# A change to a kernel

A Trainium2 kernel in raw Bass. Each change is traced through the code before it is run; then its result is given, and at the end why.

## The inputs

From the reference program:

~~~python
kernel_name = 'mk_dlrm_tower_d1_rec_r8_4e91fe'
~~~

The reference program's inputs, by name, type and shape:

~~~text
dense_ctx: float32 [512, 16]
ids: int32 [512, 39]
tbl_0: float32 [125000, 16]
tbl_1: float32 [1250, 16]
tbl_2: float32 [1000, 16]
tbl_3: float32 [1000, 16]
tbl_4: float32 [1250, 16]
tbl_5: float32 [12500, 16]
tbl_6: float32 [12500, 16]
tbl_7: float32 [1250, 16]
tbl_8: float32 [1000, 16]
tbl_9: float32 [1250, 16]
tbl_10: float32 [1000, 16]
tbl_11: float32 [1000, 16]
tbl_12: float32 [1000, 16]
tbl_13: float32 [12500, 16]
tbl_14: float32 [12500, 16]
tbl_15: float32 [1000, 16]
tbl_16: float32 [1000, 16]
tbl_17: float32 [1250, 16]
tbl_18: float32 [12500, 16]
tbl_19: float32 [125000, 16]
tbl_20: float32 [1250, 16]
tbl_21: float32 [1250, 16]
tbl_22: float32 [12500, 16]
tbl_23: float32 [12500, 16]
tbl_24: float32 [125000, 16]
tbl_25: float32 [1000, 16]
tbl_26: float32 [1000, 16]
tbl_27: float32 [1250, 16]
tbl_28: float32 [12500, 16]
tbl_29: float32 [125000, 16]
tbl_30: float32 [1250, 16]
tbl_31: float32 [1250, 16]
tbl_32: float32 [12500, 16]
tbl_33: float32 [125000, 16]
tbl_34: float32 [125000, 16]
tbl_35: float32 [12500, 16]
tbl_36: float32 [125000, 16]
tbl_37: float32 [125000, 16]
tbl_38: float32 [1000, 16]
W_top1: float32 [400, 512]
b_top1: float32 [512]
W_top2: float32 [512, 256]
b_top2: float32 [256]
W_top3: float32 [256, 1]
L0_rec_w0: float32 [1521, 128]
L0_rec_w1: float32 [4992, 128]
L0_rec_w2: float32 [4992, 128]
L0_rec_b0: float32 [128]
L0_rec_b1: float32 [128]
L0_rec_b2: float32 [128]
~~~

## The kernel

This version passes the check below.

~~~python
from contextlib import ExitStack
import concourse.bass as bass
from concourse import mybir
ALU = mybir.AluOpType
ACT = mybir.ActivationFunctionType
F32 = mybir.dt.float32
F32R = mybir.dt.float32r
I32 = mybir.dt.int32
AX_X = mybir.AxisListType.X
P = 128
BATCH = 512
FIELDS = 39
EMB = 16
UNITS = 128
LAYERS = 3
TILE_B = 32
TILES = BATCH // TILE_B
N = TILE_B * EMB
GROUP = P // TILE_B
GROUPS = -(-FIELDS // GROUP)
LAST_GROUP = FIELDS - GROUP * (GROUPS - 1)
SHIFTS = FIELDS // 2 + 1
PER_STEP = 3
STEPS0 = -(-SHIFTS // PER_STEP)
SHIFT_OF = [[PER_STEP * k + j + 1 for j in range(PER_STEP)] for k in range(STEPS0 - 1)] + [[SHIFTS - 1, 0]]
WIDE = PER_STEP * FIELDS
NARROW = 2 * FIELDS
XT_ROWS = FIELDS + SHIFTS - 1
CH = 3
CHUNKS = FIELDS // CH
SPLIT_IN = [1 if c % 3 == 2 else 2 for c in range(CHUNKS)]
SPLIT = [CH * c + r for c in range(CHUNKS) for r in range(SPLIT_IN[c])]
WHOLE = [m for m in range(FIELDS) if m not in SPLIT]
ZSLOTS = 3
USLOTS = 4
ZSTEPS = 2 * CHUNKS
UNITS_BEFORE = [sum((SPLIT_IN * 2)[:s]) for s in range(ZSTEPS + 1)]
USTEPS = UNITS_BEFORE[-1]
NORMS = LAYERS * TILES
TOP1, TOP2 = 512, 256
DENSE = 16
def build(nc, ids_in, base_in, table, xt, dense_t, w0a, w0b, ws_in, wf_in, b0, b1, b2,
          wt1, bt1, wt2, bt2, wt3, out):
    ctx = ExitStack()
    with ctx:
        def sb(name, shape, dt=F32):
            return ctx.enter_context(nc.sbuf_tensor(name, shape, dt))
        def pb(name):
            return ctx.enter_context(nc.psum_tensor(name, [P, N], F32))
        def sem(name):
            return ctx.enter_context(nc.semaphore(name))
        ids_sb = sb("ids_sb", [P, TILES * GROUPS], I32)
        base_sb = sb("base_sb", [P, GROUPS], I32)
        rows_of = sb("rows_of", [P, GROUPS], I32)
        gathered = sb("gathered", [P, GROUPS, EMB])
        x3 = sb("x3", [WIDE, N])
        xr = sb("xr", [WIDE, STEPS0, N])
        z0 = xr
        xb = sb("xb", [P, FIELDS, N])
        z = sb("z", [P, ZSLOTS, CH, N])
        zh = sb("zh", [P, USLOTS, N], F32R)
        zl = sb("zl", [P, USLOTS, N], F32R)
        w0_sb = sb("w0_sb", [WIDE, STEPS0, UNITS])
        wf = [None] + [sb(f"w{k}f", [P, len(WHOLE), UNITS]) for k in (1, 2)]
        wh = [None] + [sb(f"w{k}h", [P, len(SPLIT), UNITS], F32R) for k in (1, 2)]
        wl = [None] + [sb(f"w{k}l", [P, len(SPLIT), UNITS], F32R) for k in (1, 2)]
        w0m = z[:, :, :, :].rearrange("p a b n -> p (a b n)")[0:WIDE, 0:STEPS0 * UNITS].rearrange(
            "p (k o) -> p k o", k=STEPS0)
        STAGED = {1: CHUNKS - 8, 2: CHUNKS - 4}
        staged = [None] + [
            xb[:, CH * STAGED[k]:CH * (STAGED[k] + 4), :].rearrange("p m n -> p (m n)")[:, 0:len(SPLIT) * UNITS]
            .rearrange("p (m o) -> p m o", o=UNITS) for k in (1, 2)]
        bias = sb("bias", [P, LAYERS])
        ones = sb("ones", [P, P])
        traw = sb("traw", [P, N])
        sq = sb("sq", [P, N])
        ssum, dsum, root, inv, prod, half, rnorm = (
            sb(name, [P, TILE_B]) for name in ("ssum", "dsum", "root", "inv", "prod", "half", "rnorm"))
        feat = sb("feat", [P, LAYERS, BATCH])
        bt1_sb = sb("bt1_sb", [P, TOP1 // P])
        bt2_sb = sb("bt2_sb", [P, TOP2 // P])
        wt3_sb = sb("wt3_sb", [P, TOP2 // P])
        top = xb[:, :, :].rearrange("p m n -> p (m n)")
        wt1_sb = top[:, 0:LAYERS * TOP1].rearrange("p (k o) -> p k o", k=LAYERS)
        wt1d_sb = top[0:DENSE, LAYERS * TOP1:4 * TOP1]
        wt2_sb = top[:, 4 * TOP1:4 * TOP1 + 4 * TOP2].rearrange("p (k o) -> p k o", k=4)
        dense_sb = top[0:DENSE, 4 * TOP1 + 4 * TOP2:4 * TOP1 + 4 * TOP2 + BATCH]
        h1 = z[:, 0:2, :, :].rearrange("p a b n -> p (a b n)")[:, 0:4 * BATCH].rearrange("p (k b) -> p k b", k=4)
        h2 = z[:, 2, 0:2, :]
        y_sb = traw[0:1, :]
        acc = [pb(f"acc{k}") for k in range(LAYERS)]
        t_ps = [pb("t0_ps"), pb("t1_ps")]
        nrm = pb("nrm")
        ids_loaded = sem("ids_loaded")
        rows_ready = sem("rows_ready")
        rows_gathered = sem("rows_gathered")
        xt_written = sem("xt_written")
        w0a_loaded, w0b_loaded = sem("w0a_loaded"), sem("w0b_loaded")
        staged_loaded = [None, sem("staged1_loaded"), sem("staged2_loaded")]
        wf_loaded = sem("wf_loaded")
        wh_ready, wl_ready = sem("wh_ready"), sem("wl_ready")
        small_loaded = sem("small_loaded")
        w0_ready = sem("w0_ready")
        ones_ready = sem("ones_ready")
        x0_loaded = sem("x0_loaded")
        xb_loaded = [sem(f"xb_loaded{c}") for c in range(CHUNKS)]
        z0_ready = sem("z0_ready")
        acc0_ready = sem("acc0_ready")
        z_ready = sem("z_ready")
        whole_used = sem("whole_used")
        zh_ready, zl_ready = sem("zh_ready"), sem("zl_ready")
        unit_used = sem("unit_used")
        raw_ready = sem("raw_ready")
        ssum_ready = sem("ssum_ready")
        nrm_ready = sem("nrm_ready")
        root_ready = sem("root_ready")
        step_done = sem("step_done")
        t_ready = [sem("t0_ready"), sem("t1_ready")]
        feat_ready = sem("feat_ready")
        top_loaded = sem("top_loaded")
        h1_acc, h1_ready = sem("h1_acc"), sem("h1_ready")
        h2_acc, h2_ready = sem("h2_acc"), sem("h2_ready")
        y_acc, y_ready, y_written = sem("y_acc"), sem("y_ready"), sem("y_written")
        def slot_before(i, s):
            if s >= ZSLOTS:
                return i, s - ZSLOTS
            if isinstance(i, int) and i == 0:
                return None
            return i - 1, max(r for r in range(ZSTEPS) if r % ZSLOTS == s)
        def unit_slot_free(i, u):
            if isinstance(i, int) and i == 0 and u < USLOTS:
                return None
            return USTEPS * i + u - USLOTS + 1
        EVAC_AT, SUMS_AT, ADD_AT, ROOT_AT, NORM_AT = 1, 3, 3, 5, 6
        WRITE_AT, GATHER_FROM = 4, len(SPLIT)
        GATHERS = {GATHER_FROM: range(0, 6)} | {GATHER_FROM + 4 * n: [5 + n] for n in range(1, GROUPS - 5)}
        block = ctx.enter_context(nc.Block())
        @block.gpsimd
        def _(pool):
            nc.gpsimd.memset(ones[:, :], 1.0).then_inc(ones_ready, 1)
            pool.wait_ge(ids_loaded, 32)
            def find_rows(j):
                nc.gpsimd.tensor_tensor(rows_of[:, :], ids_sb[:, bass.ts(j, GROUPS)], base_sb[:, :],
                                        ALU.add).then_inc(rows_ready, 1)
            def gather(g):
                n = P if g < GROUPS - 1 else LAST_GROUP * TILE_B
                nc.gpsimd.indirect_dma_start(
                    gathered[0:n, g, :], None, table[:, :],
                    bass.IndirectOffsetOnAxis(rows_of[0:n, g:g + 1], 0)).then_inc(rows_gathered, 16)
            def write_fields(j):
                for first, rows in ((0, FIELDS), (FIELDS, SHIFTS - 1)):
                    full, rest = divmod(rows, GROUP)
                    blk = xt[bass.ds(j, 1), first:first + rows, :].rearrange("a m n -> (a m) n")
                    pool.dma_start(blk[0:full * GROUP, :].rearrange("(g f) (b d) -> (f b) g d", f=GROUP, d=EMB),
                                   gathered[:, 0:full, :]).then_inc(xt_written, 16)
                    pool.dma_start(blk[full * GROUP:rows, :].rearrange("f (b d) -> (f b) d", d=EMB),
                                   gathered[0:rest * TILE_B, full, :]).then_inc(xt_written, 16)
            def tile(i, write=True, find=True):
                for s in range(ZSTEPS):
                    for r in range(SPLIT_IN[s % CHUNKS]):
                        u = UNITS_BEFORE[s] + r
                        if find and u == WRITE_AT + 4:
                            find_rows(i + 2)
                        if find and u == WRITE_AT + 5:
                            pool.wait_ge(rows_ready, i + 3)
                        if find and u == GATHER_FROM - 1:
                            pool.wait_ge(xt_written, 64 * (i + 2))
                        if find and u in GATHERS:
                            for g in GATHERS[u]:
                                gather(g)
                        if write and u == WRITE_AT:
                            pool.wait_ge(rows_gathered, 16 * GROUPS * (i + 2))
                        n = unit_slot_free(i, u)
                        if n is not None:
                            pool.wait_ge(unit_used, n)
                        pool.wait_ge(zh_ready, USTEPS * i + u + 1)
                        nc.gpsimd.tensor_tensor(zl[:, u % USLOTS, :], z[:, s % ZSLOTS, r, :],
                                                zh[:, u % USLOTS, :].bitcast(F32),
                                                ALU.subtract).then_inc(zl_ready, 1)
                        if write and u == WRITE_AT:
                            write_fields(i + 1)
            find_rows(0)
            pool.wait_ge(rows_ready, 1)
            for g in range(GROUPS):
                gather(g)
            pool.wait_ge(rows_gathered, 16 * GROUPS)
            find_rows(1)
            write_fields(0)
            pool.wait_ge(xt_written, 64)
            pool.wait_ge(rows_ready, 2)
            for g in range(GROUPS):
                gather(g)
            tile(0)
            with pool.Fori(1, TILES - 2) as i:
                tile(i)
            tile(TILES - 2, find=False)
            tile(TILES - 1, write=False, find=False)
            pool.wait_ge(xt_written, 64 * TILES)
        @block.sync
        def _(sp):
            sp.dma_start(ids_sb[:, :], ids_in).then_inc(ids_loaded, 16)
            sp.dma_start(base_sb[:, :], base_in).then_inc(ids_loaded, 16)
            sp.dma_start(w0m[:, :, :], w0b).then_inc(w0b_loaded, 16)
            sp.dma_start(w0_sb[:, :, :], w0a).then_inc(w0a_loaded, 16)
            def load_layer0(i):
                sp.wait_ge(xt_written, 64 * (i + 1))
                blk = xt[bass.ds(i, 1), :, :].rearrange("a m n -> (a m) n")
                for j in range(PER_STEP):
                    sp.dma_start(x3[j * FIELDS:(j + 1) * FIELDS, :], blk[0:FIELDS, :]).then_inc(x0_loaded, 16)
                    src = bass.AP(blk.tensor, blk.offset + (j + 1) * N,
                                  [[N, FIELDS], [PER_STEP * N, STEPS0 - 1], [1, N]])
                    sp.dma_start(xr[j * FIELDS:(j + 1) * FIELDS, 0:STEPS0 - 1, :], src).then_inc(x0_loaded, 16)
                for j, s in enumerate(SHIFT_OF[-1]):
                    sp.dma_start(xr[j * FIELDS:(j + 1) * FIELDS, STEPS0 - 1, :],
                                 blk[s:s + FIELDS, :]).then_inc(x0_loaded, 16)
            def load_fields(i):
                later = not (isinstance(i, int) and i == 0)
                for c in range(CHUNKS):
                    if not later and c in STAGED.values():
                        k = 1 if c == STAGED[1] else 2
                        sp.wait_ge(wl_ready, k)
                    if later:
                        sp.wait_ge(z_ready, ZSTEPS * (i - 1) + CHUNKS + c + 1)
                    blk = xt[bass.ds(i, 1), c * CH:(c + 1) * CH, :].rearrange("a m n -> a (m n)")
                    sp.dma_start(xb[:, c * CH:(c + 1) * CH, :].rearrange("p m n -> p (m n)"),
                                 bass.AP(blk.tensor, blk.offset, [[0, P], [1, CH * N]])).then_inc(xb_loaded[c], 16)
            load_layer0(0)
            load_fields(0)
            sp.wait_ge(acc0_ready, 1)
            load_layer0(1)
            with sp.Fori(1, TILES - 1) as i:
                load_fields(i)
                load_layer0(i + 1)
            load_fields(TILES - 1)
            sp.wait_ge(z_ready, ZSTEPS * TILES)
            sp.dma_start(wt1_sb, wt1[0:LAYERS * P, :].rearrange("(k p) o -> p k o", p=P)).then_inc(top_loaded, 16)
            sp.dma_start(wt1d_sb, wt1[LAYERS * P:LAYERS * P + DENSE, :]).then_inc(top_loaded, 16)
            sp.dma_start(dense_sb, dense_t).then_inc(top_loaded, 16)
            sp.dma_start(wt2_sb, wt2.rearrange("(k p) o -> p k o", p=P)).then_inc(top_loaded, 16)
            sp.wait_ge(y_ready, 1)
            sp.dma_start(out.rearrange("b a -> a b"), y_sb).then_inc(y_written, 16)
            sp.wait_ge(y_written, 16)
        @block.scalar
        def _(act):
            for k, b in enumerate((b0, b1, b2)):
                act.dma_start(bias[:, k:k + 1], b.rearrange("(p a) -> p a", a=1)).then_inc(small_loaded, 16)
            for k in (1, 2):
                act.dma_start(staged[k], ws_in[k - 1]).then_inc(staged_loaded[k], 16)
            for k in (1, 2):
                act.dma_start(wf[k][:, :, :], wf_in[k - 1]).then_inc(wf_loaded, 16)
            act.dma_start(bt1_sb[:, :], bt1.rearrange("(k p) -> p k", p=P),
                          allow_slow_non_contiguous=True).then_inc(small_loaded, 16)
            act.dma_start(bt2_sb[:, :], bt2.rearrange("(k p) -> p k", p=P),
                          allow_slow_non_contiguous=True).then_inc(small_loaded, 16)
            act.dma_start(wt3_sb[:, :], wt3.rearrange("(k p) a -> p (k a)", p=P),
                          allow_slow_non_contiguous=True).then_inc(small_loaded, 16)
            act.wait_ge(small_loaded, 6 * 16)
            for k in (1, 2):
                act.wait_ge(staged_loaded[k], 16)
                nc.scalar.copy(wh[k][:, :, :], staged[k]).then_inc(wh_ready, 1)
            def evacuate(k, i, n):
                if k == 0:
                    act.wait_ge(acc0_ready, i + 1)
                else:
                    act.wait_ge(unit_used, USTEPS * i + k * len(SPLIT))
                if not (isinstance(n, int) and n == 0):
                    act.wait_ge(feat_ready, n)
                nc.scalar.activation(sq[:, :], acc[k][:, :], ACT.Square,
                                     bias=bias[:, k:k + 1]).then_inc(raw_ready, 1)
                nc.scalar.activation(traw[:, :], acc[k][:, :], ACT.Identity,
                                     bias=bias[:, k:k + 1]).then_inc(raw_ready, 1)
            def square_root(n):
                act.wait_ge(nrm_ready, n + 1)
                nc.scalar.activation(root[:, :], nrm[:, 0:TILE_B], ACT.Sqrt).then_inc(root_ready, 1)
            def high_parts(i, s):
                act.wait_ge(z_ready, ZSTEPS * i + s + 1)
                for r in range(SPLIT_IN[s % CHUNKS]):
                    u = UNITS_BEFORE[s] + r
                    n = unit_slot_free(i, u)
                    if n is not None:
                        act.wait_ge(unit_used, n)
                    nc.scalar.copy(zh[:, u % USLOTS, :], z[:, s % ZSLOTS, r, :]).then_inc(zh_ready, 1)
            def tile(i, first=False, last=False):
                for s in range(ZSTEPS):
                    if s == EVAC_AT and not first:
                        evacuate(2, i - 1, 3 * i)
                    if s == ROOT_AT and not first:
                        square_root(3 * i)
                    if s == CHUNKS:
                        evacuate(1, i, 3 * i + 1)
                        square_root(3 * i + 1)
                    if s == CHUNKS + EVAC_AT and not last:
                        evacuate(0, i + 1, 3 * i + 2)
                    if s == CHUNKS + ROOT_AT and not last:
                        square_root(3 * i + 2)
                    high_parts(i, s)
            evacuate(0, 0, 0)
            square_root(0)
            tile(0, first=True)
            with act.Fori(1, TILES - 1) as i:
                tile(i)
            tile(TILES - 1, last=True)
            evacuate(2, TILES - 1, NORMS - 1)
            square_root(NORMS - 1)
            for j in range(TOP1 // P):
                act.wait_ge(h1_acc, j + 1)
                nc.scalar.activation(h1[:, j, :], acc[j % 3][:, :], ACT.Relu,
                                     bias=bt1_sb[:, j:j + 1]).then_inc(h1_ready, 1)
            for j in range(TOP2 // P):
                act.wait_ge(h2_acc, j + 1)
                nc.scalar.activation(h2[:, j, :], t_ps[j][:, :], ACT.Relu,
                                     bias=bt2_sb[:, j:j + 1]).then_inc(h2_ready, 1)
            act.wait_ge(y_acc, 1)
            nc.scalar.copy(y_sb, nrm[0:1, :]).then_inc(y_ready, 1)
        @block.vector
        def _(dve):
            def products0(i):
                dve.wait_ge(x0_loaded, 16 * 8 * (i + 1))
                for k in range(STEPS0):
                    n = WIDE if k < STEPS0 - 1 else NARROW
                    nc.vector.tensor_tensor(z0[0:n, k, :], x3[0:n, :], xr[0:n, k, :],
                                            ALU.mult).then_inc(z0_ready, 1)
            def products(i, k, c):
                s = (k - 1) * CHUNKS + c
                if c == 0:
                    dve.wait_ge(t_ready[k - 1], i + 1)
                if k == 1:
                    dve.wait_ge(xb_loaded[c], 16 * (i + 1))
                before = slot_before(i, s)
                if before is not None:
                    j, r = before
                    dve.wait_ge(whole_used, ZSTEPS * j + r + 1)
                    dve.wait_ge(zl_ready, USTEPS * j + UNITS_BEFORE[r + 1])
                nc.vector.tensor_tensor(
                    z[:, s % ZSLOTS, :, :],
                    t_ps[k - 1][:, :].rearrange("p (a n) -> p a n", a=1).broadcast_to([P, CH, N]),
                    xb[:, c * CH:(c + 1) * CH, :], ALU.mult).then_inc(z_ready, 1)
            def sums(n):
                dve.wait_ge(raw_ready, 2 * (n + 1))
                if not (isinstance(n, int) and n == 0):
                    dve.wait_ge(nrm_ready, n)
                nc.vector.tensor_reduce(ssum[:, :], sq[:, :].rearrange("p (b d) -> p b d", d=EMB),
                                        axis=AX_X, op=ALU.add).then_inc(ssum_ready, 1)
                nc.vector.tensor_reduce(dsum[:, :], traw[:, :].rearrange("p (b d) -> p b d", d=EMB),
                                        axis=AX_X, op=ALU.add).then_inc(step_done, 1)
            def normalize(k, i, n):
                base = 5 * n
                dve.wait_ge(root_ready, n + 1)
                nc.vector.reciprocal(inv[:, :], root[:, :]).then_inc(step_done, 1)
                dve.wait_ge(step_done, base + 2)
                nc.vector.tensor_tensor(prod[:, :], nrm[:, 0:TILE_B], inv[:, :], ALU.mult).then_inc(step_done, 1)
                dve.wait_ge(step_done, base + 3)
                nc.vector.scalar_tensor_tensor(half[:, :], prod[:, :], -0.5, inv[:, :],
                                               ALU.mult, ALU.mult).then_inc(step_done, 1)
                dve.wait_ge(step_done, base + 4)
                nc.vector.scalar_tensor_tensor(rnorm[:, :], half[:, :], 1.5, inv[:, :],
                                               ALU.add, ALU.mult).then_inc(step_done, 1)
                dve.wait_ge(step_done, base + 5)
                if k < 2:
                    nc.vector.tensor_tensor(
                        t_ps[k][:, :].rearrange("p (b d) -> p b d", d=EMB),
                        traw[:, :].rearrange("p (b d) -> p b d", d=EMB),
                        rnorm[:, :].rearrange("p (b a) -> p b a", a=1).broadcast_to([P, TILE_B, EMB]),
                        ALU.mult).then_inc(t_ready[k], 1)
                nc.vector.tensor_tensor(feat[:, k, bass.ts(i, TILE_B)], dsum[:, :], rnorm[:, :],
                                        ALU.mult).then_inc(feat_ready, 1)
            def tile(i, first=False, last=False):
                for c in range(CHUNKS):
                    if c == SUMS_AT and not first:
                        sums(3 * i)
                    if c == NORM_AT and not first:
                        normalize(2, i - 1, 3 * i)
                    products(i, 1, c)
                if not last:
                    products0(i + 1)
                sums(3 * i + 1)
                normalize(1, i, 3 * i + 1)
                for c in range(CHUNKS):
                    if c == SUMS_AT and not last:
                        sums(3 * i + 2)
                    if c == NORM_AT and not last:
                        normalize(0, i + 1, 3 * i + 2)
                    products(i, 2, c)
            dve.wait_ge(w0a_loaded, 16)
            dve.wait_ge(w0b_loaded, 16)
            nc.vector.tensor_tensor(w0_sb[:, 0:STEPS0 - 1, :], w0_sb[:, 0:STEPS0 - 1, :],
                                    w0m[:, 0:STEPS0 - 1, :], ALU.add).then_inc(w0_ready, 1)
            nc.vector.tensor_tensor(w0_sb[0:FIELDS, STEPS0 - 1, :], w0_sb[0:FIELDS, STEPS0 - 1, :],
                                    w0m[0:FIELDS, STEPS0 - 1, :], ALU.add).then_inc(w0_ready, 1)
            for k in (1, 2):
                dve.wait_ge(wh_ready, k)
                nc.vector.tensor_tensor(wl[k][:, :, :], staged[k], wh[k][:, :, :].bitcast(F32),
                                        ALU.subtract).then_inc(wl_ready, 1)
            products0(0)
            sums(0)
            normalize(0, 0, 0)
            tile(0, first=True)
            with dve.Fori(1, TILES - 1) as i:
                tile(i)
            tile(TILES - 1, last=True)
            sums(NORMS - 1)
            normalize(2, TILES - 1, NORMS - 1)
        @block.tensor
        def _(pe):
            def layer0(i, steps, evacuated=None):
                for k in steps:
                    if k == 0 and evacuated is not None:
                        pe.wait_ge(raw_ready, evacuated)
                    n = WIDE if k < STEPS0 - 1 else NARROW
                    pe.wait_ge(z0_ready, STEPS0 * i + k + 1)
                    last = nc.tensor.matmul(acc[0][:, :], w0_sb[0:n, k, :], z0[0:n, k, :],
                                            start=(k == 0), stop=(k == STEPS0 - 1))
                if steps[-1] == STEPS0 - 1:
                    last.then_inc(acc0_ready, 1)
            def layer(i, k, chunks, evacuated=None):
                for c in chunks:
                    if c == 0 and evacuated is not None:
                        pe.wait_ge(raw_ready, evacuated)
                    s = (k - 1) * CHUNKS + c
                    pe.wait_ge(z_ready, ZSTEPS * i + s + 1)
                    for r in range(SPLIT_IN[c], CH):
                        last = nc.tensor.matmul(acc[k][:, :], wf[k][:, WHOLE.index(CH * c + r), :],
                                                z[:, s % ZSLOTS, r, :], start=(c == 0 and r == SPLIT_IN[0]), stop=False)
                    last.then_inc(whole_used, 1)
                    for r in range(SPLIT_IN[c]):
                        u = UNITS_BEFORE[s] + r
                        w, q = SPLIT.index(CH * c + r), u % USLOTS
                        pe.wait_ge(zl_ready, USTEPS * i + u + 1)
                        nc.tensor.matmul(acc[k][:, :], wh[k][:, w, :], zl[:, q, :], start=False, stop=False)
                        nc.tensor.matmul(acc[k][:, :], wl[k][:, w, :], zh[:, q, :], start=False, stop=False)
                        nc.tensor.matmul(acc[k][:, :], wh[k][:, w, :], zh[:, q, :], start=False,
                                         stop=(w == len(SPLIT) - 1)).then_inc(unit_used, 1)
            def add_partitions(n):
                pe.wait_ge(ssum_ready, n + 1)
                if not (isinstance(n, int) and n == 0):
                    pe.wait_ge(feat_ready, n)
                nc.tensor.matmul(nrm[:, 0:TILE_B], ones[:, :], ssum[:, :],
                                 start=True, stop=True).then_inc(nrm_ready, 1)
            def tile(i, first=False, last=False):
                layer(i, 1, range(0, ADD_AT), None if first else 2 * (3 * i - 1))
                if not first:
                    add_partitions(3 * i)
                layer(i, 1, range(ADD_AT, CHUNKS))
                if not last:
                    layer0(i + 1, range(0, 4), 2 if first else 2 * (3 * i))
                add_partitions(3 * i + 1)
                if not last:
                    layer0(i + 1, range(4, STEPS0))
                layer(i, 2, range(0, ADD_AT), None if first else 2 * (3 * i + 1))
                if not last:
                    add_partitions(3 * i + 2)
                layer(i, 2, range(ADD_AT, CHUNKS))
            pe.wait_ge(w0_ready, 2)
            pe.wait_ge(ones_ready, 1)
            layer0(0, range(STEPS0))
            add_partitions(0)
            pe.wait_ge(wf_loaded, 32)
            pe.wait_ge(wl_ready, 2)
            tile(0, first=True)
            with pe.Fori(1, TILES - 1) as i:
                tile(i)
            tile(TILES - 1, last=True)
            add_partitions(NORMS - 1)
            pe.wait_ge(top_loaded, 64)
            pe.wait_ge(small_loaded, 6 * 16)
            pe.wait_ge(feat_ready, NORMS)
            for j in range(TOP1 // P):
                if j == 3:
                    pe.wait_ge(h1_ready, 1)
                o = slice(j * P, (j + 1) * P)
                for k in range(LAYERS):
                    nc.tensor.matmul(acc[j % 3][:, :], wt1_sb[:, k, o], feat[:, k, :], start=(k == 0), stop=False)
                nc.tensor.matmul(acc[j % 3][:, :], wt1d_sb[:, o], dense_sb[:, :],
                                 start=False, stop=True).then_inc(h1_acc, 1)
            for j in range(TOP2 // P):
                for k in range(TOP1 // P):
                    pe.wait_ge(h1_ready, k + 1)
                    last = nc.tensor.matmul(t_ps[j][:, :], wt2_sb[:, k, j * P:(j + 1) * P], h1[:, k, :],
                                            start=(k == 0), stop=(k == TOP1 // P - 1))
                last.then_inc(h2_acc, 1)
            for k in range(TOP2 // P):
                pe.wait_ge(h2_ready, k + 1)
                last = nc.tensor.matmul(nrm[0:1, :], wt3_sb[:, k:k + 1], h2[:, k, :],
                                        start=(k == 0), stop=(k == TOP2 // P - 1))
            last.then_inc(y_acc, 1)
def kernel(**inputs):
    import numpy as np
    import concourse.bacc as bacc
    from concourse import mybir as mb
    from concourse.bass_utils import run_bass_kernel_spmd as run
    a = {name: np.ascontiguousarray(v) for name, v in inputs.items()}
    tables = [a[f"tbl_{f}"] for f in range(FIELDS)]
    vocab = [t.shape[0] for t in tables]
    starts = np.concatenate([[0], np.cumsum(vocab)])[:FIELDS]
    ids = np.zeros((BATCH, GROUPS * GROUP), np.int32)
    ids[:, :FIELDS] = a["ids"]
    ids = ids.reshape(TILES, TILE_B, GROUPS, GROUP).transpose(3, 1, 0, 2).reshape(P, TILES * GROUPS)
    base = np.zeros(GROUPS * GROUP, np.int32)
    base[:FIELDS] = starts
    base = np.repeat(base.reshape(GROUPS, GROUP).T, TILE_B, axis=0)
    w0 = a["L0_rec_w0"].reshape(FIELDS, FIELDS, UNITS)
    w0a, w0b = (np.zeros((WIDE, STEPS0, UNITS), np.float32) for _ in range(2))
    h = np.arange(FIELDS)
    for k, shifts in enumerate(SHIFT_OF):
        for j, s in enumerate(shifts):
            w0a[j * FIELDS:(j + 1) * FIELDS, k] = w0[h, (h + s) % FIELDS]
            w0b[j * FIELDS:(j + 1) * FIELDS, k] = w0[(h + s) % FIELDS, h]
    w12 = np.stack(
        [a[f"L0_rec_w{k}"].reshape(FIELDS, UNITS, UNITS).transpose(1, 0, 2) for k in (1, 2)])
    ws, wf = (np.ascontiguousarray(w12[:, :, fields]) for fields in (SPLIT, WHOLE))
    ins = {
        "ids": np.ascontiguousarray(ids), "base": np.ascontiguousarray(base), "table": np.concatenate(tables),
        "dense_t": np.ascontiguousarray(a["dense_ctx"].T), "w0a": w0a, "w0b": w0b,
        "ws": ws, "wf": wf, "b0": a["L0_rec_b0"], "b1": a["L0_rec_b1"],
        "b2": a["L0_rec_b2"], "wt1": a["W_top1"], "bt1": a["b_top1"], "wt2": a["W_top2"], "bt2": a["b_top2"],
        "wt3": a["W_top3"],
    }
    nc = bacc.Bacc("TRN2", target_bir_lowering=False, num_devices=1)
    t = {n: nc.dram_tensor(f"in_{n}", v.shape, mb.dt.from_np(v.dtype), kind="ExternalInput").ap()
         for n, v in ins.items()}
    xt = nc.dram_tensor("xt", [TILES, XT_ROWS, N], mb.dt.float32, kind="Internal").ap()
    out = nc.dram_tensor("out_y", [BATCH, 1], mb.dt.float32, kind="ExternalOutput").ap()
    build(nc, t["ids"], t["base"], t["table"], xt, t["dense_t"], t["w0a"], t["w0b"], t["ws"], t["wf"],
          t["b0"], t["b1"], t["b2"], t["wt1"], t["bt1"], t["wt2"], t["bt2"], t["wt3"], out)
    r = run(nc, [{f"in_{n}": v for n, v in ins.items()}], core_ids=[0])
    return r.results[0]["out_y"]
~~~

## The check

Each version is built for the chip and then run in the instruction-level simulator with its race detector on. The run must end, and the outputs must be finite and agree with the reference within bounds. A version can fail by a data race, a semaphore race, a deadlock, NaN or inf, wrong values, a read of memory that it has not written, or a refusal by the build. The simulator fills memory that was never written with NaN and refuses most reads of bytes that still belong to an earlier tile.

## Change 1, to the kernel above

~~~diff
--- before.py
+++ after.py
@@ -28,13 +28,13 @@
 XT_ROWS = FIELDS + SHIFTS - 1
 CH = 3
 CHUNKS = FIELDS // CH
-SPLIT_IN = [1 if c % 3 == 2 else 2 for c in range(CHUNKS)]
-SPLIT = [CH * c + r for c in range(CHUNKS) for r in range(SPLIT_IN[c])]
-WHOLE = [m for m in range(FIELDS) if m not in SPLIT]
+SPLIT_IN = [1 if c % 3 == 2 else 2 for c in range(CHUNKS)] + [0] + [1 if c in (6, 12) else 2 for c in range(1, CHUNKS)]
+SPLIT = {k: [CH * c + r for c in range(CHUNKS) for r in range(SPLIT_IN[(k - 1) * CHUNKS + c])] for k in (1, 2)}
+WHOLE = {k: [m for m in range(FIELDS) if m not in SPLIT[k]] for k in (1, 2)}
 ZSLOTS = 3
 USLOTS = 4
 ZSTEPS = 2 * CHUNKS
-UNITS_BEFORE = [sum((SPLIT_IN * 2)[:s]) for s in range(ZSTEPS + 1)]
+UNITS_BEFORE = [sum(SPLIT_IN[:s]) for s in range(ZSTEPS + 1)]
 USTEPS = UNITS_BEFORE[-1]
 NORMS = LAYERS * TILES
 TOP1, TOP2 = 512, 256
@@ -61,14 +61,14 @@
         zh = sb("zh", [P, USLOTS, N], F32R)
         zl = sb("zl", [P, USLOTS, N], F32R)
         w0_sb = sb("w0_sb", [WIDE, STEPS0, UNITS])
-        wf = [None] + [sb(f"w{k}f", [P, len(WHOLE), UNITS]) for k in (1, 2)]
-        wh = [None] + [sb(f"w{k}h", [P, len(SPLIT), UNITS], F32R) for k in (1, 2)]
-        wl = [None] + [sb(f"w{k}l", [P, len(SPLIT), UNITS], F32R) for k in (1, 2)]
+        wf = [None] + [sb(f"w{k}f", [P, len(WHOLE[k]), UNITS]) for k in (1, 2)]
+        wh = [None] + [sb(f"w{k}h", [P, len(SPLIT[k]), UNITS], F32R) for k in (1, 2)]
+        wl = [None] + [sb(f"w{k}l", [P, len(SPLIT[k]), UNITS], F32R) for k in (1, 2)]
         w0m = z[:, :, :, :].rearrange("p a b n -> p (a b n)")[0:WIDE, 0:STEPS0 * UNITS].rearrange(
             "p (k o) -> p k o", k=STEPS0)
         STAGED = {1: CHUNKS - 8, 2: CHUNKS - 4}
         staged = [None] + [
-            xb[:, CH * STAGED[k]:CH * (STAGED[k] + 4), :].rearrange("p m n -> p (m n)")[:, 0:len(SPLIT) * UNITS]
+            xb[:, CH * STAGED[k]:CH * (STAGED[k] + 4), :].rearrange("p m n -> p (m n)")[:, 0:len(SPLIT[k]) * UNITS]
             .rearrange("p (m o) -> p m o", o=UNITS) for k in (1, 2)]
         bias = sb("bias", [P, LAYERS])
         ones = sb("ones", [P, P])
@@ -132,7 +132,8 @@
                 return None
             return USTEPS * i + u - USLOTS + 1
         EVAC_AT, SUMS_AT, ADD_AT, ROOT_AT, NORM_AT = 1, 3, 3, 5, 6
-        WRITE_AT, GATHER_FROM = 4, len(SPLIT)
+        ADD0_AT = 3
+        FIND_AT, GATHER_FROM = 8, UNITS_BEFORE[CHUNKS]
         GATHERS = {GATHER_FROM: range(0, 6)} | {GATHER_FROM + 4 * n: [5 + n] for n in range(1, GROUPS - 5)}
         block = ctx.enter_context(nc.Block())
         @block.gpsimd
@@ -147,29 +148,19 @@
                 nc.gpsimd.indirect_dma_start(
                     gathered[0:n, g, :], None, table[:, :],
                     bass.IndirectOffsetOnAxis(rows_of[0:n, g:g + 1], 0)).then_inc(rows_gathered, 16)
-            def write_fields(j):
-                for first, rows in ((0, FIELDS), (FIELDS, SHIFTS - 1)):
-                    full, rest = divmod(rows, GROUP)
-                    blk = xt[bass.ds(j, 1), first:first + rows, :].rearrange("a m n -> (a m) n")
-                    pool.dma_start(blk[0:full * GROUP, :].rearrange("(g f) (b d) -> (f b) g d", f=GROUP, d=EMB),
-                                   gathered[:, 0:full, :]).then_inc(xt_written, 16)
-                    pool.dma_start(blk[full * GROUP:rows, :].rearrange("f (b d) -> (f b) d", d=EMB),
-                                   gathered[0:rest * TILE_B, full, :]).then_inc(xt_written, 16)
-            def tile(i, write=True, find=True):
+            def tile(i, ahead=True):
                 for s in range(ZSTEPS):
-                    for r in range(SPLIT_IN[s % CHUNKS]):
+                    for r in range(SPLIT_IN[s]):
                         u = UNITS_BEFORE[s] + r
-                        if find and u == WRITE_AT + 4:
+                        if ahead and u == FIND_AT:
                             find_rows(i + 2)
-                        if find and u == WRITE_AT + 5:
+                        if ahead and u == FIND_AT + 1:
                             pool.wait_ge(rows_ready, i + 3)
-                        if find and u == GATHER_FROM - 1:
+                        if ahead and u == GATHER_FROM - 1:
                             pool.wait_ge(xt_written, 64 * (i + 2))
-                        if find and u in GATHERS:
+                        if ahead and u in GATHERS:
                             for g in GATHERS[u]:
                                 gather(g)
-                        if write and u == WRITE_AT:
-                            pool.wait_ge(rows_gathered, 16 * GROUPS * (i + 2))
                         n = unit_slot_free(i, u)
                         if n is not None:
                             pool.wait_ge(unit_used, n)
@@ -177,15 +168,12 @@
                         nc.gpsimd.tensor_tensor(zl[:, u % USLOTS, :], z[:, s % ZSLOTS, r, :],
                                                 zh[:, u % USLOTS, :].bitcast(F32),
                                                 ALU.subtract).then_inc(zl_ready, 1)
-                        if write and u == WRITE_AT:
-                            write_fields(i + 1)
             find_rows(0)
             pool.wait_ge(rows_ready, 1)
             for g in range(GROUPS):
                 gather(g)
             pool.wait_ge(rows_gathered, 16 * GROUPS)
             find_rows(1)
-            write_fields(0)
             pool.wait_ge(xt_written, 64)
             pool.wait_ge(rows_ready, 2)
             for g in range(GROUPS):
@@ -193,15 +181,23 @@
             tile(0)
             with pool.Fori(1, TILES - 2) as i:
                 tile(i)
-            tile(TILES - 2, find=False)
-            tile(TILES - 1, write=False, find=False)
-            pool.wait_ge(xt_written, 64 * TILES)
+            with pool.Fori(TILES - 2, TILES) as i:
+                tile(i, ahead=False)
         @block.sync
         def _(sp):
             sp.dma_start(ids_sb[:, :], ids_in).then_inc(ids_loaded, 16)
             sp.dma_start(base_sb[:, :], base_in).then_inc(ids_loaded, 16)
             sp.dma_start(w0m[:, :, :], w0b).then_inc(w0b_loaded, 16)
             sp.dma_start(w0_sb[:, :, :], w0a).then_inc(w0a_loaded, 16)
+            def write_fields(j):
+                sp.wait_ge(rows_gathered, 16 * GROUPS * (j + 1))
+                for first, rows in ((0, FIELDS), (FIELDS, SHIFTS - 1)):
+                    full, rest = divmod(rows, GROUP)
+                    blk = xt[bass.ds(j, 1), first:first + rows, :].rearrange("a m n -> (a m) n")
+                    sp.dma_start(blk[0:full * GROUP, :].rearrange("(g f) (b d) -> (f b) g d", f=GROUP, d=EMB),
+                                   gathered[:, 0:full, :]).then_inc(xt_written, 16)
+                    sp.dma_start(blk[full * GROUP:rows, :].rearrange("f (b d) -> (f b) d", d=EMB),
+                                   gathered[0:rest * TILE_B, full, :]).then_inc(xt_written, 16)
             def load_layer0(i):
                 sp.wait_ge(xt_written, 64 * (i + 1))
                 blk = xt[bass.ds(i, 1), :, :].rearrange("a m n -> (a m) n")
@@ -224,12 +220,15 @@
                     blk = xt[bass.ds(i, 1), c * CH:(c + 1) * CH, :].rearrange("a m n -> a (m n)")
                     sp.dma_start(xb[:, c * CH:(c + 1) * CH, :].rearrange("p m n -> p (m n)"),
                                  bass.AP(blk.tensor, blk.offset, [[0, P], [1, CH * N]])).then_inc(xb_loaded[c], 16)
+            write_fields(0)
             load_layer0(0)
             load_fields(0)
+            write_fields(1)
             sp.wait_ge(acc0_ready, 1)
             load_layer0(1)
             with sp.Fori(1, TILES - 1) as i:
                 load_fields(i)
+                write_fields(i + 1)
                 load_layer0(i + 1)
             load_fields(TILES - 1)
             sp.wait_ge(z_ready, ZSTEPS * TILES)
@@ -245,9 +244,9 @@
             for k, b in enumerate((b0, b1, b2)):
                 act.dma_start(bias[:, k:k + 1], b.rearrange("(p a) -> p a", a=1)).then_inc(small_loaded, 16)
             for k in (1, 2):
-                act.dma_start(staged[k], ws_in[k - 1]).then_inc(staged_loaded[k], 16)
+                act.dma_start(staged[k], ws_in[k]).then_inc(staged_loaded[k], 16)
             for k in (1, 2):
-                act.dma_start(wf[k][:, :, :], wf_in[k - 1]).then_inc(wf_loaded, 16)
+                act.dma_start(wf[k][:, :, :], wf_in[k]).then_inc(wf_loaded, 16)
             act.dma_start(bt1_sb[:, :], bt1.rearrange("(k p) -> p k", p=P),
                           allow_slow_non_contiguous=True).then_inc(small_loaded, 16)
             act.dma_start(bt2_sb[:, :], bt2.rearrange("(k p) -> p k", p=P),
@@ -262,7 +261,7 @@
                 if k == 0:
                     act.wait_ge(acc0_ready, i + 1)
                 else:
-                    act.wait_ge(unit_used, USTEPS * i + k * len(SPLIT))
+                    act.wait_ge(unit_used, USTEPS * i + UNITS_BEFORE[k * CHUNKS])
                 if not (isinstance(n, int) and n == 0):
                     act.wait_ge(feat_ready, n)
                 nc.scalar.activation(sq[:, :], acc[k][:, :], ACT.Square,
@@ -274,7 +273,7 @@
                 nc.scalar.activation(root[:, :], nrm[:, 0:TILE_B], ACT.Sqrt).then_inc(root_ready, 1)
             def high_parts(i, s):
                 act.wait_ge(z_ready, ZSTEPS * i + s + 1)
-                for r in range(SPLIT_IN[s % CHUNKS]):
+                for r in range(SPLIT_IN[s]):
                     u = UNITS_BEFORE[s] + r
                     n = unit_slot_free(i, u)
                     if n is not None:
@@ -341,27 +340,28 @@
                     dve.wait_ge(nrm_ready, n)
                 nc.vector.tensor_reduce(ssum[:, :], sq[:, :].rearrange("p (b d) -> p b d", d=EMB),
                                         axis=AX_X, op=ALU.add).then_inc(ssum_ready, 1)
-                nc.vector.tensor_reduce(dsum[:, :], traw[:, :].rearrange("p (b d) -> p b d", d=EMB),
-                                        axis=AX_X, op=ALU.add).then_inc(step_done, 1)
             def normalize(k, i, n):
                 base = 5 * n
                 dve.wait_ge(root_ready, n + 1)
                 nc.vector.reciprocal(inv[:, :], root[:, :]).then_inc(step_done, 1)
+                dve.wait_ge(step_done, base + 1)
+                nc.vector.tensor_tensor(prod[:, :], nrm[:, 0:TILE_B], inv[:, :], ALU.mult).then_inc(step_done, 1)
                 dve.wait_ge(step_done, base + 2)
-                nc.vector.tensor_tensor(prod[:, :], nrm[:, 0:TILE_B], inv[:, :], ALU.mult).then_inc(step_done, 1)
-                dve.wait_ge(step_done, base + 3)
                 nc.vector.scalar_tensor_tensor(half[:, :], prod[:, :], -0.5, inv[:, :],
                                                ALU.mult, ALU.mult).then_inc(step_done, 1)
-                dve.wait_ge(step_done, base + 4)
+                dve.wait_ge(step_done, base + 3)
                 nc.vector.scalar_tensor_tensor(rnorm[:, :], half[:, :], 1.5, inv[:, :],
                                                ALU.add, ALU.mult).then_inc(step_done, 1)
-                dve.wait_ge(step_done, base + 5)
+                dve.wait_ge(step_done, base + 4)
                 if k < 2:
                     nc.vector.tensor_tensor(
                         t_ps[k][:, :].rearrange("p (b d) -> p b d", d=EMB),
                         traw[:, :].rearrange("p (b d) -> p b d", d=EMB),
                         rnorm[:, :].rearrange("p (b a) -> p b a", a=1).broadcast_to([P, TILE_B, EMB]),
                         ALU.mult).then_inc(t_ready[k], 1)
+                nc.vector.tensor_reduce(dsum[:, :], traw[:, :].rearrange("p (b d) -> p b d", d=EMB),
+                                        axis=AX_X, op=ALU.add).then_inc(step_done, 1)
+                dve.wait_ge(step_done, base + 5)
                 nc.vector.tensor_tensor(feat[:, k, bass.ts(i, TILE_B)], dsum[:, :], rnorm[:, :],
                                         ALU.mult).then_inc(feat_ready, 1)
             def tile(i, first=False, last=False):
@@ -418,18 +418,18 @@
                         pe.wait_ge(raw_ready, evacuated)
                     s = (k - 1) * CHUNKS + c
                     pe.wait_ge(z_ready, ZSTEPS * i + s + 1)
-                    for r in range(SPLIT_IN[c], CH):
-                        last = nc.tensor.matmul(acc[k][:, :], wf[k][:, WHOLE.index(CH * c + r), :],
-                                                z[:, s % ZSLOTS, r, :], start=(c == 0 and r == SPLIT_IN[0]), stop=False)
+                    for r in range(SPLIT_IN[s], CH):
+                        last = nc.tensor.matmul(acc[k][:, :], wf[k][:, WHOLE[k].index(CH * c + r), :],
+                                                z[:, s % ZSLOTS, r, :], start=(c == 0 and r == SPLIT_IN[s]), stop=False)
                     last.then_inc(whole_used, 1)
-                    for r in range(SPLIT_IN[c]):
+                    for r in range(SPLIT_IN[s]):
                         u = UNITS_BEFORE[s] + r
-                        w, q = SPLIT.index(CH * c + r), u % USLOTS
+                        w, q = SPLIT[k].index(CH * c + r), u % USLOTS
                         pe.wait_ge(zl_ready, USTEPS * i + u + 1)
                         nc.tensor.matmul(acc[k][:, :], wh[k][:, w, :], zl[:, q, :], start=False, stop=False)
                         nc.tensor.matmul(acc[k][:, :], wl[k][:, w, :], zh[:, q, :], start=False, stop=False)
                         nc.tensor.matmul(acc[k][:, :], wh[k][:, w, :], zh[:, q, :], start=False,
-                                         stop=(w == len(SPLIT) - 1)).then_inc(unit_used, 1)
+                                         stop=(w == len(SPLIT[k]) - 1)).then_inc(unit_used, 1)
             def add_partitions(n):
                 pe.wait_ge(ssum_ready, n + 1)
                 if not (isinstance(n, int) and n == 0):
@@ -442,10 +442,10 @@
                     add_partitions(3 * i)
                 layer(i, 1, range(ADD_AT, CHUNKS))
                 if not last:
-                    layer0(i + 1, range(0, 4), 2 if first else 2 * (3 * i))
+                    layer0(i + 1, range(0, ADD0_AT), 2 if first else 2 * (3 * i))
                 add_partitions(3 * i + 1)
                 if not last:
-                    layer0(i + 1, range(4, STEPS0))
+                    layer0(i + 1, range(ADD0_AT, STEPS0))
                 layer(i, 2, range(0, ADD_AT), None if first else 2 * (3 * i + 1))
                 if not last:
                     add_partitions(3 * i + 2)
@@ -505,13 +505,12 @@
         for j, s in enumerate(shifts):
             w0a[j * FIELDS:(j + 1) * FIELDS, k] = w0[h, (h + s) % FIELDS]
             w0b[j * FIELDS:(j + 1) * FIELDS, k] = w0[(h + s) % FIELDS, h]
-    w12 = np.stack(
-        [a[f"L0_rec_w{k}"].reshape(FIELDS, UNITS, UNITS).transpose(1, 0, 2) for k in (1, 2)])
-    ws, wf = (np.ascontiguousarray(w12[:, :, fields]) for fields in (SPLIT, WHOLE))
+    w12 = {k: a[f"L0_rec_w{k}"].reshape(FIELDS, UNITS, UNITS).transpose(1, 0, 2) for k in (1, 2)}
+    ws, wf = ({k: np.ascontiguousarray(w12[k][:, fields[k]]) for k in (1, 2)} for fields in (SPLIT, WHOLE))
     ins = {
         "ids": np.ascontiguousarray(ids), "base": np.ascontiguousarray(base), "table": np.concatenate(tables),
         "dense_t": np.ascontiguousarray(a["dense_ctx"].T), "w0a": w0a, "w0b": w0b,
-        "ws": ws, "wf": wf, "b0": a["L0_rec_b0"], "b1": a["L0_rec_b1"],
+        "w1s": ws[1], "w2s": ws[2], "w1f": wf[1], "w2f": wf[2], "b0": a["L0_rec_b0"], "b1": a["L0_rec_b1"],
         "b2": a["L0_rec_b2"], "wt1": a["W_top1"], "bt1": a["b_top1"], "wt2": a["W_top2"], "bt2": a["b_top2"],
         "wt3": a["W_top3"],
     }
@@ -520,7 +519,8 @@
          for n, v in ins.items()}
     xt = nc.dram_tensor("xt", [TILES, XT_ROWS, N], mb.dt.float32, kind="Internal").ap()
     out = nc.dram_tensor("out_y", [BATCH, 1], mb.dt.float32, kind="ExternalOutput").ap()
-    build(nc, t["ids"], t["base"], t["table"], xt, t["dense_t"], t["w0a"], t["w0b"], t["ws"], t["wf"],
+    build(nc, t["ids"], t["base"], t["table"], xt, t["dense_t"], t["w0a"], t["w0b"],
+          {1: t["w1s"], 2: t["w2s"]}, {1: t["w1f"], 2: t["w2f"]},
           t["b0"], t["b1"], t["b2"], t["wt1"], t["bt1"], t["wt2"], t["bt2"], t["wt3"], out)
     r = run(nc, [{f"in_{n}": v for n, v in ins.items()}], core_ids=[0])
     return r.results[0]["out_y"]
~~~

### Trace

1. The hunks, in order.
 - `SPLIT_IN` becomes 26 entries, one per z step. `SPLIT` and `WHOLE` become per-layer dicts, and `UNITS_BEFORE` is re-summed.
 - `wf`, `wh`, `wl` and `staged` take per-layer lengths.
 - `WRITE_AT` is dropped; `ADD0_AT = 3`, `FIND_AT = 8` and `GATHER_FROM = UNITS_BEFORE[CHUNKS]` appear.
 - Pool loses `write_fields`, its per-tile `rows_gathered` wait and its final `xt_written` wait. Its last two tiles become a `Fori`.
 - SP gains `write_fields` (reads `gathered`, writes `xt`, increments `xt_written`).
 - ACT: weight indices, the `evacuate` threshold and the `high_parts` range.
 - DVE: the `dsum` reduce moves into `normalize`, and the `step_done` waits are renumbered.
 - PE: per-layer splits, and layer 0 is cut at 3 instead of 4.
 - Host: four weight inputs replace two.

2. Unit counts. Layer 1 has ones at c = 2, 5, 8, 11, so 9*2+4 = 22. Layer 2 has 0 at c = 0, ones at 6 and 12, and ten twos, so 22. `USTEPS` = 44, `UNITS_BEFORE[13]` = `UNITS_BEFORE[14]` = 22, `UNITS_BEFORE[26]` = 44. Each layer has 22 split and 17 whole fields, as before, so SBUF does not grow. Each `staged` region holds 4*3*512 = 6144 words and needs 2816. Region 1 is chunks 5 to 8, region 2 is 9 to 12, and `load_fields(0)` waits `wl_ready` 1 at c = 5 and 2 at c = 9.

3. Does the step with no units (s = 13) break a count? PE runs r = 0, 1, 2 as whole matmuls, with `start` at r == `SPLIT_IN[13]` = 0, so acc[2] is started exactly once. `last.then_inc(whole_used, 1)` always has a matmul, since no step has three split fields. ACT's `high_parts(i, 13)` waits and does nothing. DVE at s = 16 reuses slot 1 and waits `whole_used` 26i+14 and `zl_ready` 44i+22. Only PE read slot 1 at s = 13, so the first wait covers it. Layer 1 ends in chunk 12 with two units, layer 2 in chunk 12 with one. Thus `unit_used` 44i+22 and 44i+44 follow the final matmul of acc[1] and acc[2], and `stop` falls at w = 21 in both. 44 is a multiple of 4, so zh/zl slots stay aligned across tiles.

4. SP as writer. Prologue: Pool gathers tile 0, raising `rows_gathered` to 160. SP's `write_fields(0)` waits 160, then issues four DMAs giving `xt_written` 64. Pool waits 64 before overwriting `gathered` with tile 1. SP does `load_layer0(0)` and `load_fields(0)`, then waits 320 for tile 1. In tile i Pool waits `xt_written` 64(i+2) at u = 21 and starts gathers for i+2 at u = 22; for i = 0 that is 128, reached by `write_fields(1)`. Last trips: Pool i = 13 finds and gathers tile 15; SP trip i = 14 waits 16*10*16 = 2560 and writes tile 15. All ten gathers fall at u = 22 (six), 26, 30, 34 and 38.

5. Can those semaphores be met by the wrong increments? Gathers for i+2 start only after `xt_written` 64(i+2), which needs SP past its wait of 160(i+2). Writes for i+2 start only after SP waited 64(i+2) in `load_layer0(i+1)`. Each wait therefore counts complete groups only. The removed final Pool wait is covered by SP's `load_layer0(15)` wait of 1024.

6. Can SP and Pool deadlock? At u = 21 of tile i Pool needs `write_fields(i+1)`, which follows `load_fields(i)`. The last chunk there waits `z_ready` 26(i-1)+26 = 26i, all of tile i-1, whose Pool units do not depend on tile i. The gathers for i+1 were issued by u = 38 of tile i-1. No cycle. DVE's `products0(i+1)` needs SP's loads before layer 2; Pool's layer 1 units and earlier gathers suffice for them.

7. SP's DMAs: the forms read `gathered` with dim 0 as partitions, inner runs of 16 fp32, same dtype, no transpose. For 39 rows: full 9, rest 3 (96 partitions). For 19 rows: full 4, rest 3. These are plain stores, legal for HWDGE and well below 65,535 descriptors per engine.

8. What did the removed `rows_gathered` wait also protect? `find_rows(i+2)` at u = 8 overwrites `rows_of`, which the gathers of tile i+1 use as offsets. Formerly Pool waited 160(i+2) at u = 4. Now nothing before u = 8 of tile i waits for those transfers: `xb_loaded`, `zh_ready` and `unit_used` do not lead back to them, and `xt_written` 64(i+2) is waited only at u = 21. In tile 0 the ten gathers sit directly before the first units. So data landing is unordered with the rewrite. Are the offsets still read by then?

9. The Trainium skill's DMA page says Q7 cores 0-1 compute the descriptors on Pool, so the offsets are consumed when Pool handles the gather, before the SDMA engines move data. The GPSIMD page warns that the cores are not mutually ordered, so Pool program order is not enough. Here Pool at u = 8 of tile 0 has, at u = 7, waited `unit_used` 4. That needs PE to have used unit 3, whose `zl_ready` came from a Pool tensor_tensor after the gathers, complete on all eight cores. In a middle tile the last gather is at u = 38 of tile i-1, and later units were likewise waited for. Descriptor generation is thereby ordered. If the detector holds the offset read open until DMA completion, this is a race; the printed lines do not settle that. It remains a risk.

10. DVE renumbering: base = 5n, reciprocal gives +1, `prod` +2, `half` +3, `rnorm` +4, `dsum` +5, and each reader waits for its producer's value. `traw` is now read later, but ACT overwrites it only after `feat_ready` n, and that increment follows the wait on `dsum`. The old `dsum` and `rnorm` are free: `root_ready` n+1 follows `nrm_ready` n+1, which follows PE's `feat_ready` n. `sums` still waits for both raw writes.

11. PE with `ADD0_AT` = 3: steps 0-2, then `add_partitions(3i+1)`, then 3-6. `ssum_ready` 3i+2 comes from DVE after `products0(i+1)`, which needs no PE progress past that point. acc[0] and nrm are different banks, and the k == 0 wait is still in the first part.

12. Pool's `Fori(TILES - 2, TILES)` covers 14 and 15. With a register i every `unit_slot_free` gives 44i+u-3, right for i > 0. Host: `w12[k][:, fields[k]]` is [128, 22 or 17, 128], matching the tiles, and dict keys 1 and 2 match `ws_in[k]`, `wf_in[k]`.

13. Forecast: counts, slots and handshakes close. The riskiest access is the `rows_of` rewrite at u = 8; it is closed by the `unit_used` wait behind Pool's descriptor generation, provided offsets count as read there. A pass is more likely than a data race on `rows_of`.

Verdict before the run: it passes the check (chance of passing: 66 in 100).

### Result

The version failed with a data race.

~~~text
RaceCondition: Single-core race (core 0)
WRITE(rows_of) without proper synchronization with prior op READ(rows_of) that updates rows_gathered to 176, but this WRITE only waited on rows_gathered >= 160.
Prior Instruction I-92 :  PL DMACopy out=[dt.float32@gathered_set:[[160, 128], [1, 16]]] in=[dt.float32@in_table_set:[[16, 1148500], [1, 16]], dt.int32@rows_of_set:[[10, 128], [1, 1]], R[Pool_last_index_90]] queue=qPoolDynamic mode=Copy oob_is_err=True cce_op=AluOpType.bypass single_packet=False ant_dge_precooked=False  update:S[rows_gathered]+=16
Current Instruction I-140 :  PL TensorTensor out=[dt.int32@rows_of_set:[[10, 128], [1, 10]]] in=[dt.int32@ids_sb_set+20:[[160, 128], [1, 10]], dt.int32@base_sb_set:[[10, 128], [1, 10]]] op=AluOpType.add  update:S[rows_ready]++1
~~~

## Trying a fix

Step 8. I-92, raising `rows_gathered` to 176, is tile 1's first gather; I-140 is `find_rows(2)`, behind only >= 160. The count stays open until the transfer completes, so step 9's chain falls short. The rewrite needs 16 * GROUPS * (i + 2), first 320; SP's own wait orders nothing on Pool.

~~~diff
--- before.py
+++ after.py
@@ -154,4 +154,5 @@
                         u = UNITS_BEFORE[s] + r
                         if ahead and u == FIND_AT:
+                            pool.wait_ge(rows_gathered, 16 * GROUPS * (i + 2))
                             find_rows(i + 2)
                         if ahead and u == FIND_AT + 1:
~~~

The wait covers all ten gathers of tile i+1 before `rows_of` changes: 320 for i = 0 and 2400 for i = 13. They were issued before tile i, so the wait needs nothing later from Pool and cannot deadlock. Gathers for i+2 start only at u = 22, so the count is not filled early. `find_rows(1)` already waits 160. What remains is a second fault hidden by the first, in the moved writes or the new splits. Chance of passing: 90 in 100.

The patched version passed the check.

The run confirms that the added wait orders the `rows_of` rewrite; the patched version was not run on a chip. The patch cures the fault and keeps the writes on SP. It gives up rewriting `rows_of` while those transfers are in flight; a second `rows_of` buffer could keep that. "SP's own wait orders nothing on Pool" is too strong: it reaches Pool through `xt_written` at u = 21, after the rewrite.

## Why change 1 failed

The deciding rule comes from the message: in this kernel, with no drain on Pool in between, the gather's read of its offsets stays open until its completion increment is waited for. Before the change, the `rows_gathered` wait at `WRITE_AT`, u = 4, gave that order ahead of the rewrite.

Harm on a chip is unclear: the DMA page has Q7 cores build the descriptors, and unit 3's completion suggests that the offsets are consumed by then (not run).

The trace in hindsight. Step 8 found the pair and the missing wait. Step 9 went wrong in resting the order on "so the offsets are consumed when Pool handles the gather". The check does not count the read as over there, and for the chip that sentence was an inference from where the descriptors are computed. Waiting `unit_used` 4 orders later Pool compute, not the gather's completion.

The printed code would have shown it: the only increment a gather gives is `.then_inc(rows_gathered, 16)`. After the change, the wait for tile 1's gathers is SP's, and it reaches Pool through `xt_written` at u = 21, after the write at u = 8. The check has a race detector, so that missing chain should have weighed more.

Step 13 carried the same assumption into the verdict. The patched version needed no other change to pass.

To carry over. When a DMA writer and its completion wait move to another queue, list every buffer the old wait protected, the gather's offset tile included, and find the completion chain that reaches each rewrite before it is issued.
